# A change to a kernel

A Trainium2 kernel in raw Bass. Each change is traced through the code before it is run; then its result is given, and at the end why.

## The inputs

From the reference program:

~~~python
kernel_name = 'mk_prb_d1_jaxref_r8_b8db9f'
~~~

The reference program's inputs, by name, type and shape:

~~~text
L0_attn_x: float32 [4, 512, 256]
L0_attn_Wq: float32 [256, 256]
L0_attn_Wk: float32 [256, 16]
L0_attn_Wv: float32 [256, 16]
L0_attn_Wo: float32 [256, 256]
L0_attn_bo: float32 [256]
L0_ffn_router_w: float32 [256, 64]
L0_ffn_router_bias: float32 [64]
L0_ffn_wg: float32 [64, 256, 64]
L0_ffn_wu: float32 [64, 256, 64]
L0_ffn_wd: float32 [64, 64, 256]
L0_ffn_swg: float32 [2, 256, 256]
L0_ffn_swu: float32 [2, 256, 256]
L0_ffn_swd: float32 [2, 256, 256]
~~~

## The kernel

This version passes the check below. Parts that the changes do not touch are left out, as marked.

~~~python
import itertools
from contextlib import ExitStack
import numpy as np
import concourse.bass as bass
from concourse import mybir
B, L, D = 4, 512, 256
H, HD = 16, 16
ROT = HD // 4
WINDOW = 64
ROPE_BASE = 10000.0
MASKED = -1.0e9
E, F, TOPK = 64, 64, 4
S, HS = 2, 256
P = 128
NT = B * L // P
TPB = L // P
NC = D // P
QB = P // WINDOW
NBLK = NT * TOPK + E - 1
GS = 4
NGRP = -(-NBLK // GS)
NQK = (H + 1) * HD
NPROJ = NQK + HD + E
# ... lines 24 to 34 left out
WE = 2 * NC * F
# ... lines 36 to 38 left out
def layout_constants():
# ... lines 40 to 44 left out
    f32 = {
        "ident": np.eye(P),
        "cos": rows(np.cos(theta)),
        "sin": rows(np.sin(theta)),
        "ends": np.tile(P * np.arange(E), (P, 1)),
# ... lines 50 to 83 left out
SEMAPHORES = (
    "x0 x1 x2 x3 edges picks c32 router wproj c16 bias scattered wsh wshd wo v1_0 v1_1 v1_2 v1_3 placed0 placed1 bo base_stored "
    "w0 w1 w2 w3 w4 w5 w6 w7 wdn0 wdn1 wdn2 wdn3 wdn4 wdn5 wdn6 wdn7 acc0 acc1 acc2 acc3 xrow0 xrow1 xrow2 xrow3 xrow4 xrow5 xrow6 xrow7 y0 y1 out "
    "x_T kvr proj q_T k_T by_query max_T by_key weighted o_T a_T shared projected g_T up down "
    "totals ranked expert_row attended "
    "root normed_act xT_out logit proj_q kv_out expo q_part q_out exp aT th gT_out silu y_out "
    "stats moments var scaled rs normed biased route member totals_read rank_read slots rows "
    "q_left diag wslice shifted gate k_out k_near o_out max mpart max_out rden a_tok ah hs h y_out_dve gT_dve expert_read with_x based sum "
    "v_fill fill prep roped k_split weights down_weights x_bo "
).split() + [f"fetched{T}" for T in range(NT - 1)] + [f"last_fetched{k}" for k in range(TOPK)]
# ... lines 94 to 109 left out
def build(nc, x, Wq, Wk, Wv, Wo, bo, router_w, router_bias, wg, wu, wd, swg, swu, swd, c32, c16, edges, w32, w16, out):
# ... lines 111 to 113 left out
    ctx = ExitStack()
    s = {n: ctx.enter_context(nc.semaphore("s_" + n)) for n in SEMAPHORES}
    def sb(name, shape, dt=f32):
        return ctx.enter_context(nc.sbuf_tensor(name, shape, dt))
    def in_steps(v, *dims):
        return bass.AP(v.tensor, v.offset, [list(v.ap[0])] + [list(d) for d in dims])
    psum = ctx.enter_context(nc.psum_tensor("bank", [P, 8 * 512], f32))
    bank = [psum[:, i * 512:(i + 1) * 512] for i in range(8)]
    cf, cb = sb("cf", [P, c32.shape[1]]), sb("cb", [P, c16.shape[1]], bf16)
    xnT = sb("xnT", [P, NC, NT * P])
    wall = sb("wall", [P, E * WE])
    wdn = sb("wdn", [P, E * P])
    xall = sb("xall", [P, NT * TOPK * D])
    spare = sb("spare", [P, 5760])
    bias_sb = sb("bias_sb", [P, E])
    slot_i, y_row = sb("slot_i", [P, NT, TOPK], i32), sb("y_row", [P, NT, TOPK], i32)
    gate = sb("gate", [P, NT, TOPK])
    wslice = sb("wslice", [1, 3, P], i32)
    small = sb("small", [P, 1152])
    unread = sb("unread", [P, 1])
    base_d = nc.dram_tensor("base_d", (NT, P, D), f32, kind="Internal").ap()
    xs_d = nc.dram_tensor("xs_d", (NT * P * TOPK, D), f32, kind="Internal").ap()
    y_d = nc.dram_tensor("y_d", (NBLK * P, D), f32, kind="Internal").ap()
    k32, k16 = columns(cf, w32), columns(cb, w16)
    ident, identb = k32["ident"], k16["identb"]
# ... lines 139 to 144 left out
    total, ends, starts, cmp = sm.take(E), sm.take(E), sm.take(2 * E), sm.take(E)
# ... lines 146 to 151 left out
    EG = 8
    GW = EG * WE
    x_b = x.rearrange("b (t p) d -> b p t d", p=P)
    xio = Region(wall[:, 6 * GW:])
    x_in = [xio.take(TPB * D).rearrange("p (t d) -> p t d", d=D) for _ in range(B)]
    early = Region(spare)
    x_n = [early.take(TPB * D).rearrange("p (t d) -> p t d", d=D) for _ in range(B)]
    ar = Region(xall)
# ... lines 160 to 171 left out
    SCORES_AT = ar.o // D
# ... lines 173 to 178 left out
    a_tok = ar.take(D)
# ... lines 180 to 184 left out
    wo_sb = ar.take(NC * D).rearrange("p (c d) -> p c d", c=NC)
    rt = Region(wdn)
    logit = rt.take(NT * E).rearrange("p (t e) -> p t e", e=E)
    biased = rt.take(NT * (E + TOPK)).rearrange("p (t e) -> p t e", e=E + TOPK)
    left_over = rt.take(NT * (E + TOPK)).rearrange("p (t e) -> p t e", e=E + TOPK)
    assert rt.o >= 3 * EG * P
    member = rt.take(NT * E, bf16).rearrange("p (t e) -> p t e", e=E)
    lifted = rt.take(NT * E).rearrange("p (t e) -> p t e", e=E)
    expo = rt.take(NT * E).rearrange("p (t e) -> p t e", e=E)
    pos8 = rt.take(NT * 8).rearrange("p (t k) -> p t k", k=8)
    gate8 = rt.take(NT * 8).rearrange("p (t k) -> p t k", k=8)
    expert, gate_of = [rt.take(NT * TOPK).rearrange("p (t k) -> p t k", k=TOPK) for _ in range(2)]
    kN = rt.take(3 * NQG * P, bf16).rearrange("p (a u n) -> p a u n", a=3, u=NQG)
    near_of = lambda T: 0 if T % TPB == 0 else 1 + (T - T // TPB - 1) % 2
    bo_sb = rt.take(D)
    same = rt.take(NT * TOPK * TOPK).rearrange("p (t k i) -> p t k i", k=TOPK, i=TOPK)
    NX, NW = 8, 4
    rg = Region(spare)
    wcur = [rg.take(WE) for _ in range(NW)]
# ... lines 204 to 212 stand in the diff
    picks = yb[0][0:MROWS * NQG, 0:2, :].rearrange("p j d -> p (j d)").bitcast(bf16).rearrange("p (u n) -> p u n", n=P)
    aTb = yb[1][:, 0, :].rearrange("p (c n) -> p c n", c=NC)
    ob = yb[1][:, 1, :]
    XB = NT * TOPK
    x_half = [xall[:, c * P:] for c in range(NC)]
    wall_v = wall[:, :].rearrange("p (e n) -> p e n", n=WE)
    wdn_v = wdn[:, :].rearrange("p (e d) -> p e d", d=P)
    GN = GT * P
    af = Region(xall)
    wsh = af.take(NC * 2 * S * HS).rearrange("p (c g n f) -> p c g n f", c=NC, g=2, n=S)
    wshd = af.take(FC * D).rearrange("p (k d) -> p k d", k=FC)
    LATE_AT = af.o // D + E - 1
    acc = af.take(NT * D).rearrange("p (t d) -> p t d", t=NT)
    ACC_AT = af.o // D + E - 1
    hs = [af.take(FC * GN).rearrange("p (k n) -> p k n", k=FC) for _ in range(2)]
    th, ah = [af.take(GN) for _ in range(2)], [af.take(GN) for _ in range(2)]
    yk = wall[:, 0:NT * TOPK * D].rearrange("p (t k d) -> p t k d", t=NT, k=TOPK)
# ... lines 230 to 234 left out
    LOADS = {"wproj": 3 * 16, "wsh": 2 * S * 16, "wo": 4 * 16, "w": 2 * NC * 16, "wdn": 2 * 16}
# ... lines 236 to 238 left out
    def shared_units():
        for i in range(NHID):
            yield "hidden", i
# ... lines 242 to 247 left out
    shared_bank = lambda T: bank[5 + T % 2][:, 0:D]
    FETCH_FIRST = 4
    SUM_FIRST = (10, 11, 12)
    FIRST = 10
# ... lines 252 to 255 left out
    NORM = ((0,), (1,), (2, 3))
    on_act = lambda T: T % TPB >= TPB // 2
    ready = lambda T: (s["normed_act" if on_act(T) else "normed"], T // TPB * (TPB // 2) + T % (TPB // 2) + 1)
    AHEAD = (2,)
    LATE_TILES = (((3,), (), (4, 5), (6,)), ((7,), (), (), (8,))) + tuple(((), (), (t,), ()) for t in range(9, NT))
    late_tile = lambda T, i: LATE_TILES[T][i] if T < len(LATE_TILES) else ()
    proj_bank = lambda T: bank[5 if T in (4, 6) else 7]
    KVR = P
    KV_AT = 2
    kvr_of = lambda T: psum[:, KV_AT * 512 + T * KVR:KV_AT * 512 + (T + 1) * KVR]
    kvr_of_tiles = lambda lo, hi: psum[:, KV_AT * 512 + lo * KVR:KV_AT * 512 + hi * KVR].rearrange("p (t n) -> p t n", n=KVR)
    BUSY = 18
    in_group = lambda G: range(G * GS, min((G + 1) * GS, NBLK))
    up_bank_of = lambda G: bank[1 + G % 2]
# ... lines 270 to 276 stand in the diff
        wide_reader = []
        def wide_free():
            if wide_reader:
                sem, n = wide_reader[-1]
                pe.wait_ge(sem, n)
        def small_free():
            if small_reader:
                sem, n = small_reader[-1]
                pe.wait_ge(sem, n)
        def transpose_x(T):
            b, t = divmod(T, TPB)
            if T == 0:
                pe.wait_ge(s["c32"], 16)
            sem, n = ready(T)
# ... lines 291 to 293 left out
            pe.transpose(bank[T % 2][:, 0:P], x_n[b][:, t, 0::NC], ident)
            pe.transpose(bank[T % 2][:, P:2 * P], x_n[b][:, t, 1::NC], ident).then_inc(s["x_T"], 1)
        def keys_and_logits(T):
# ... lines 297 to 300 left out
            for c in range(NC):
                ins = pe.matmul(kvr_of(T)[:, 0:2 * HD + E], xnT[:, c, T * P:(T + 1) * P], wproj[:, c, H * HD:],
# ... lines 303 to 313 left out
        def project(T):
# ... lines 315 to 319 left out
            elif T == 6:
# ... lines 321 to 415 left out
        def tokens(T):
            pe.wait_ge(s["o_out"], T + 1)
            small_free()
            for g in range(4):
                ins = pe.transpose(small_bank[:, g * P:(g + 1) * P], oT[:, g, :], ident)
            ins.then_inc(s["o_T"], 1)
            small_reader.append((s["a_tok"], T + 1))
        def attention(T):
            pe.wait_ge(s["a_tok"], T + 1)
            for c in range(NC):
                ins = pe.transpose(small_bank[:, c * P:(c + 1) * P], a_tok[:, c * P:(c + 1) * P], ident)
            ins.then_inc(s["a_T"], 1)
            small_reader.append((s["aT"], T + 1))
        def project_out(T):
            if T == 0:
                pe.wait_ge(s["wo"], LOADS["wo"])
            pe.wait_ge(s["aT"], T + 1)
            wide_free()
            for c in range(NC):
                ins = pe.matmul(bank[7][:, 0:D], aTb[:, c, :], wo_sb[:, c, :], start=c == 0, stop=c == NC - 1)
            ins.then_inc(s["attended"], 1)
            wide_reader.append((s["with_x"], T + 1))
        def totals():
            small_free()
            for i in range(2):
                pe.wait_ge(s["member"], i + 1)
                for t in range(8):
                    ins = pe.matmul(small_bank[:, i * E:(i + 1) * E], k16["ones"], member[:, 8 * i + t, :],
# ... lines 444 to 446 left out
        def rank(i):
# ... lines 448 to 452 left out
            ranks = bank[2 + i][:, :].rearrange("p (t e) -> p t e", e=E)
            pe.matmul(ranks, k16["before"], here, start=True, stop=False, skip_group_check=True)
            for t in range(7):
                pe.matmul(ranks[:, t + 1:, :], k16["ones"], member[:, 8 * i + t, :].unsqueeze(1).to_broadcast([P, 7 - t, E]),
# ... lines 457 to 463 left out
        def hidden(i, half):
            g, k = divmod(i, FC)
            ex, f0 = divmod(k * P, HS)
            if half == 0:
                if i == 0:
                    pe.wait_ge(s["wsh"], LOADS["wsh"])
                if i == 2:
                    pe.wait_ge(s["y_out"], 2 * NGRP - 2)
                    pe.wait_ge(s["y_out_dve"], 2)
                if i >= 3:
                    pe.wait_ge(s["hs"], i - 2)
            for c in range(NC):
                ins = pe.matmul((gate_bank(i), up_bank(i))[half], wsh[:, c, half, ex, f0:f0 + P],
                                xnT[:, c, g * GN:(g + 1) * GN], start=c == 0, stop=c == NC - 1)
            if half == 1:
                ins.then_inc(s["shared"], 1)
        def shared():
            for kind, i in shared_units():
                if kind == "hidden":
                    if i > 0:
                        hidden(i, 0)
                        hidden(i, 1)
# ... lines 486 to 496 left out
        def turn(b):
            pe.wait_ge(s[f"xrow{b % NX}"], (b // NX + 1) * 16)
            if b >= 2:
                sem, n = turned(b - 2)
                pe.wait_ge(sem, n)
            elif b == 0:
                pe.wait_ge(s["max"], XT(NT - 1))
            else:
                pe.wait_ge(s["q_out"], 2 * NT)
            o = turn_bank(b)
            for c in range(NC):
                ins = pe.transpose(o[:, c * P:(c + 1) * P], xrow[b % NX][:, c::NC], ident)
            ins.then_inc(s["g_T"], 1)
        def turns(lo, hi):
            for b in range(lo, hi):
                turn(b)
        block_reg = [[ctx.enter_context(pe.register(f"block{n}_{i}")) for i in range(GS)] for n in range(2)]
        def find(G):
            if G == 0:
                pe.wait_ge(s["wslice"], 1)
            pe.load(block_reg[G % 2], wslice[0:1, 2, G * GS:(G + 1) * GS])
        def up(i):
            G, j = divmod(i, GS)
            if i == GS:
                pe.wait_ge(s["exp"], XT(NT - 1))
            if i < XB:
                sem, n = turned(i)
                pe.wait_ge(sem, n)
            pe.wait_ge(s["weights"], i + 1)
            o = pe.snap(block_reg[G % 2][j], min_val=0, max_val=(XB - 1) * D)
            for c in range(NC):
                ins = pe.matmul(up_bank_of(G)[:, j * P:(j + 1) * P], wcur[i % NW][:, c * 2 * F:(c + 1) * 2 * F],
                                x_half[c][:, bass.ds(o, P)], start=c == 0, stop=c == NC - 1)
            ins.then_inc(s["up"], 1)
        def ups(G):
            for i in in_group(G):
                up(i)
        def down(G):
            if G == 0:
                pe.wait_ge(s["o_out"], NT)
                pe.wait_ge(s["exp"], XT(NT - 1))
            if G == 1:
                pe.wait_ge(s["aT"], NT)
                pe.wait_ge(s["with_x"], NT)
            pe.wait_ge(s["h"], G + 1)
            pe.wait_ge(s["down_weights"], in_group(G).stop)
            if G >= 2:
                pe.wait_ge(s["y_out"], 2 * (G - 1))
            for i in in_group(G):
                j = i % GS
                for half, o in enumerate(y_banks(G)):
                    rows64 = slice(half * F, (half + 1) * F)
                    ins = pe.matmul(o[:, j * P:(j + 1) * P], hT[G % 2][rows64, j * P:(j + 1) * P],
                                    down_weights_of(G)[j][rows64, :],
                                    start=True, stop=True)
                    if i == in_group(G).stop - 1:
                        ins.then_inc(s["down"], 1)
# ... lines 554 to 570 left out
        for T in range(NT):
# ... lines 572 to 611 left out
            if 1 < T < NT - 1:
                project_out(T - 2)
# ... lines 614 to 617 left out
        project_out(NT - 3)
        turns(0, 2)
        scores(NT - 1, 1, 0)
        tokens(NT - 2)
        scores(NT - 1, 1, 1)
        weigh(NT - 1, 0)
        turns(2, 4)
        weigh(NT - 1, 1)
        attention(NT - 2)
        turns(4, 6)
        project_out(NT - 2)
        tokens(NT - 1)
        find(0)
        up(0)
        up(1)
        turns(6, 8)
        up(2)
# ... lines 635 to 657 stand in the diff
        act.dma_start(cf[:, :], c32).then_inc(s["c32"], 16)
        act.dma_start(wproj[:, :, NQK + HD:], rows(router_w)).then_inc(s["router"], 16)
        def root(n):
            ts = slice(NORM[n][0] * TPB, (NORM[n][-1] + 1) * TPB)
            act.wait_ge(s["var"], n + 1)
            act.activation(newt[:, ts], var[:, ts], ACT.Sqrt).then_inc(s["root"], 1)
        def normalize(T):
            b, t = divmod(T, TPB)
            n = min(b, 2)
            act.wait_ge(s["scaled"], 2 * n + 2)
            act.activation(x_n[b][:, t, :], x_in[b][:, t, :], ACT.Identity, bias=newt[:, T:T + 1],
                           scale=rstd[:, T:T + 1]).then_inc(s["normed_act"], 1)
        def copy_xT(T):
            act.wait_ge(s["x_T"], T + 1)
            act.activation(xnT[:, :, T * P:(T + 1) * P], bank[T % 2][:, 0:D].rearrange("p (c n) -> p c n", c=NC),
# ... lines 673 to 681 left out
        def copy_logits(i):
            act.wait_ge(s["biased"], i + 1)
            act.activation(logit[:, 8 * i:8 * i + 8, :], kvr_of_tiles(8 * i, 8 * i + 8)[:, :, 2 * HD:2 * HD + E],
# ... lines 685 to 710 left out
        def attention(T):
            act.wait_ge(s["a_T"], T + 1)
            if T:
                act.wait_ge(s["attended"], T)
            act.activation(aTb, small_bank[:, 0:D].rearrange("p (c n) -> p c n", c=NC), ACT.Copy).then_inc(s["aT"], 1)
# ... lines 716 to 718 left out
        def shared():
            for i in range(NHID):
                act.wait_ge(s["shared"], i + 1)
                if i >= 2:
                    act.wait_ge(s["ah"], i - 1)
                act.activation(th[i % 2], gate_bank(i), ACT.Tanh, scale=0.5).then_inc(s["th"], 1)
        def turn(b):
            if b == 1:
                act.wait_ge(s["q_left"], 2 * NT)
                act.wait_ge(s["weighted"], QB * (NT - 2))
            elif b == FIRST + 1:
                act.wait_ge(s["k_T"], NT)
                act.wait_ge(s["q_T"], 2 * NT)
                act.wait_ge(s["proj"], NT)
                act.wait_ge(s["weighted"], QB * NT)
            elif b in (SCORES_AT, SCORES_AT + 1):
# ... lines 735 to 740 stand in the diff
            n = len(in_group(G)) * P
            act.wait_ge(s["up"], in_group(G).stop)
            if G:
                act.wait_ge(s["h"], G)
            act.activation(sg[0:F, 0:n], up_bank_of(G)[0:F, 0:n], ACT.Silu).then_inc(s["silu"], 1)
        def copy_y(G):
            n = len(in_group(G))
            act.wait_ge(s["down"], 2 * (G + 1))
            if G == 1:
                act.wait_ge(s["base_stored"], NT * 16)
            if G >= 2:
                act.wait_ge(s[f"y{G % 2}"], G // 2 * 16)
            for half, o in enumerate(y_banks(G)[0:2 if G < NGRP - 2 else 1]):
                act.activation(yb[G % 2][:, 0:n, half * P:(half + 1) * P], o[:, 0:n * P].rearrange("p (j d) -> p j d", d=P),
                               ACT.Copy).then_inc(s["y_out"], 1)
        act.wait_ge(s["v_fill"], 3)
        act.activation(unread[:, :], v1[:, 0, 0:1], ACT.Sqrt)
# ... lines 758 to 796 left out
        for T in range(NT):
# ... lines 798 to 823 left out
            if T == 0:
                act.wait_ge(s["c32"], 16)
                act.activation(unread[:, :], ident[:, 0:1], ACT.Exp)
            if T == EXPONENTS:
                exponents()
        scores(NT - 1, 0, 0)
        scores(NT - 1, 0, 1)
        turn(1)
        scores(NT - 1, 1, 0)
        scores(NT - 1, 1, 1)
        act.activation(unread[:, :], ident[:, 0:1], ACT.Silu)
        turn(3)
        attention(NT - 2)
        turn(5)
        turn(7)
# ... lines 839 to 857 stand in the diff
        def rs(ins):
            rs_n[0] += 1
            ins.then_inc(s["rs"], 1)
            dve.wait_ge(s["rs"], rs_n[0])
        def statistics(b, tiles):
            dve.wait_ge(s[f"x{b}"], 16)
            for t in tiles:
                dve.bn_stats(stats[:, b % 2 * TPB + t, :], x_in[b][:, t, :]).then_inc(s["stats"], 1)
        def moments(b):
            for t in range(TPB):
                dve.wait_ge(s["stats"], b * TPB + t + 1)
                dve.bn_aggr(mv[:, b * TPB + t, :], stats[:, b % 2 * TPB + t, :]).then_inc(s["moments"], 1)
        def variance(n):
            ts = slice(NORM[n][0] * TPB, (NORM[n][-1] + 1) * TPB)
# ... lines 872 to 951 left out
        def add_x(T):
            b, t = divmod(T, TPB)
            dve.wait_ge(s["attended"], T + 1)
            dve.wait_ge(s["x_bo"], T + 1)
            if T:
                dve.wait_ge(s["base_stored"], T * 16)
            dve.tensor_tensor(ob, bank[7][:, 0:D], x_in[b][:, t, :], ALU.add).then_inc(s["with_x"], 1)
        def turn(b):
            if b == 0:
                dve.wait_ge(s["q_part"], 3 * NT)
                dve.wait_ge(s["k_T"], NT)
                dve.wait_ge(s["weighted"], QB * (NT - 2))
            elif b == FIRST:
                dve.wait_ge(s["q_T"], 2 * NT)
                dve.wait_ge(s["proj"], NT)
                dve.wait_ge(s["weighted"], QB * NT)
            elif b in (SCORES_AT, SCORES_AT + 1):
# ... lines 969 to 974 stand in the diff
        def chain(ins):
            route_n[0] += 1
            ins.then_inc(s["route"], 1)
            dve.wait_ge(s["route"], route_n[0])
        over_k = lambda v: v.unsqueeze(2).to_broadcast([P, NT, TOPK])
        def routing():
            dve.wait_ge(s["bias"], 16)
            dve.wait_ge(s["c32"], 16)
            dve.wait_ge(s["c16"], 16)
            chain(dve.memset(biased[:, :, E:], BEYOND))
            for i in range(2):
                ts = slice(8 * i, 8 * i + 8)
                dve.wait_ge(s["kvr"], ts.stop)
                dve.wait_ge(s["kv_out"], 2 * (i + 1))
                dve.tensor_tensor(biased[:, ts, 0:E], kvr_of_tiles(ts.start, ts.stop)[:, :, 2 * HD:2 * HD + E],
                                  bias_sb[:, :].unsqueeze(1).to_broadcast([P, 8, E]), ALU.add).then_inc(s["biased"], 1)
                dve.wait_ge(s["biased"], i + 1)
                for t in range(8 * i, 8 * i + 8):
                    ins = dve.max(top8[:, t, :], biased[:, t, 0:E])
                chain(ins)
                chain(dve.memset(top8[:, ts, TOPK:], BEYOND))
# ... lines 996 to 999 left out
                dve.tensor_tensor(member[:, ts, :], left_over[:, ts, 0:E], biased[:, ts, 0:E],
# ... lines 1001 to 1003 left out
            dve.tensor_copy(starts, small_bank[:, 0:2 * E].rearrange("p (i e) -> p i e", i=2)).then_inc(s["totals_read"], 1)
# ... lines 1005 to 1012 left out
            for i in range(2):
                ts = slice(8 * i, 8 * i + 8)
                dve.wait_ge(s["ranked"], i + 1)
                dve.tensor_tensor(lifted[:, ts, :], bank[2 + i][:, :].rearrange("p (t e) -> p t e", e=E),
                                  starts[:, i, :].unsqueeze(1).to_broadcast([P, 8, E]), ALU.add).then_inc(s["rank_read"], 1)
# ... lines 1018 to 1021 left out
                dve.tensor_scalar(slot_i[:, ts, :], pos8[:, ts, 0:TOPK], -LIFT, None, ALU.add).then_inc(s["slots"], 1)
# ... lines 1023 to 1026 left out
            chain(dve.tensor_scalar(blk_expert, blk_expert, float(E - 1), None, ALU.min))
            chain(dve.tensor_scalar(diag, ident, blk_expert, None, ALU.mult))
            dve.memset(onesf, 1.0).then_inc(s["diag"], 1)
            yield
            for i in range(4):
# ... lines 1032 to 1035 left out
                if i == 1:
                    dve.wait_ge(s["logit"], 2)
                    chain(dve.tensor_reduce(emax, logit, AX.X, ALU.max))
                    dve.tensor_tensor(expo, logit, emax.unsqueeze(2).to_broadcast([P, NT, E]),
                                      ALU.subtract).then_inc(s["shifted"], 1)
                    yield
            chain(dve.tensor_copy(expert, arg8[:, :, 0:TOPK]))
            chain(dve.tensor_scalar(pos8[:, :, 0:TOPK], pos8[:, :, 0:TOPK], -LIFT, None, ALU.add))
            dve.scalar_tensor_tensor(y_row[:, :, :], expert, float(P), pos8[:, :, 0:TOPK], ALU.mult,
# ... lines 1045 to 1062 left out
            chain(dve.tensor_copy(gate_of, arg8[:, :, 0:TOPK]))
            by_slot = lambda v: v.unsqueeze(3).to_broadcast([P, NT, TOPK, TOPK])
            by_size = lambda v: v.unsqueeze(2).to_broadcast([P, NT, TOPK, TOPK])
            chain(dve.tensor_tensor(same, by_slot(expert), by_size(gate_of), ALU.is_equal))
            chain(dve.tensor_tensor(same, same, by_size(gate8[:, :, 0:TOPK]), ALU.mult))
# ... lines 1068 to 1078 left out
            chain(dve.tensor_scalar(wslice[0:1, 0, :], erow[0:1, :], float(WE), None, ALU.mult))
            yield
            chain(dve.tensor_scalar(wslice[0:1, 1, :], erow[0:1, :], float(P), None, ALU.mult))
            chain(dve.scalar_tensor_tensor(diag[0:1, :], erow[0:1, :], -1.0, k16["ramp"][0:1, :], ALU.mult, ALU.add))
            chain(dve.tensor_scalar(diag[0:1, :], diag[0:1, :], float(NT * TOPK - 1), None, ALU.min))
            dve.tensor_scalar(wslice[0:1, 2, :], diag[0:1, :], float(D), None, ALU.mult).then_inc(s["wslice"], 1)
        def hidden(G):
            n = len(in_group(G)) * P
            dve.wait_ge(s["silu"], G + 1)
            if G >= 2:
                dve.wait_ge(s["down"], 2 * (G - 1))
            for half in (slice(0, F), slice(F, P)):
                ins = dve.tensor_tensor(hT[G % 2][half, 0:n], up_bank_of(G)[F:P, 0:n], sg[0:F, 0:n], ALU.mult)
            ins.then_inc(s["h"], 1)
        def copy_last_y(G):
            n = len(in_group(G))
            dve.wait_ge(s["down"], 2 * (G + 1))
            dve.wait_ge(s[f"y{G % 2}"], G // 2 * 16)
            dve.tensor_copy(yb[G % 2][:, 0:n, P:2 * P], y_banks(G)[1][:, 0:n * P].rearrange("p (j d) -> p j d", d=P)).then_inc(s["y_out_dve"], 1)
# ... lines 1098 to 1107 left out
        def add_shared(T):
            dve.wait_ge(s[f"acc{T // TPB}"], 16)
            if T in SUM_FIRST:
                dve.wait_ge(s["sum"], TOPK * (T + 1))
            dve.wait_ge(s["projected"], T + 1)
            dve.tensor_tensor(acc[:, T, :], acc[:, T, :], shared_bank(T), ALU.add).then_inc(s["based"], 1)
        def sum_up(T):
# ... lines 1115 to 1119 left out
            if T < NT - 1:
                dve.wait_ge(s[f"fetched{T}"], TOPK * 16)
            for k in range(TOPK):
                if T == NT - 1:
                    dve.wait_ge(s[f"last_fetched{k}"], 16)
                if k:
                    dve.wait_ge(s["sum"], TOPK * T + k)
# ... lines 1127 to 1152 left out
        next(route)
        leave(1, 0)
        next(route)
# ... lines 1156 to 1158 left out
        next(route)
        for T in range(NT):
            steps = route_at(T)
# ... lines 1162 to 1168 left out
            for _ in range(steps[0]):
                next(route, None)
            maxima(T, 1)
            split(T)
            for _ in range(steps[1]):
                next(route, None)
# ... lines 1175 to 1177 left out
            for _ in range(steps[2]):
                next(route, None)
            if T + 1 < NT:
                near(T + 1)
            if T:
                output(T - 1)
            if T > 1 and T < NT - 1:
                add_x(T - 2)
        turn(0)
        add_x(NT - 3)
        tokens(NT - 2)
        turn(2)
        output(NT - 1)
        turn(4)
        add_x(NT - 2)
        tokens(NT - 1)
# ... lines 1194 to 1210 stand in the diff
            if i >= FC:
                add_shared(i - FC)
                sum_up(i - FC)
        shared_hidden(NHID - 2)
        sum_up(10)
        shared_hidden(NHID - 1)
        sum_up(11)
        add_shared(10)
        add_shared(11)
        sum_up(12)
        add_shared(12)
        add_shared(13)
        sum_up(13)
        add_shared(14)
        add_shared(15)
        sum_up(14)
        sum_up(15)
    def gpsimd(pool):
# ... lines 1229 to 1273 left out
            yield
            prep(pool.tensor_tensor(rope[1], x12, over(k32["sin"]), ALU.mult))
            yield
            pool.tensor_tensor(x12[:, :, 0], rope[0][:, :, 0], rope[1][:, :, 1], ALU.subtract)
            yield
            pool.tensor_tensor(x12[:, :, 1], rope[0][:, :, 1], rope[1][:, :, 0], ALU.add).then_inc(s["roped"], 1)
            yield
        def scatter():
            pool.wait_ge(s["normed"], NT // 2)
            pool.wait_ge(s["normed_act"], NT // 2)
            for T in range(NT):
                b, t = divmod(T, TPB)
                pool.wait_ge(s["slots"], T // (NT // 2) + 1)
                for k in range(TOPK):
# ... lines 1288 to 1322 stand in the diff
            pool.wait_ge(s["normed"], (b + 1) * TPB // 2)
            pool.wait_ge(s["normed_act"], (b + 1) * TPB // 2)
            for t in range(TPB):
                pool.tensor_tensor(x_in[b][:, t, :], x_in[b][:, t, :], bo_sb, ALU.add).then_inc(s["x_bo"], 1)
        def rotate_whole(T):
            for _ in rotate(T):
                pass
        add_bias(0)
        rotate_whole(0)
        prepare_k(0)
        rotate_whole(1)
        prepare_k(1)
        prepare_k(2)
        rotate_whole(2)
        rotate_whole(3)
        prepare_k(3)
        rotate_whole(4)
        for b in range(1, B):
            add_bias(b)
        slots = scatter()
        for T in range(NT):
            pieces = rotate(T + TPB) if 0 < T < NT - TPB else iter(())
            if T:
                for i in range(SCATTERED_AT(T)):
                    if i < 2:
                        pool.wait_ge(s["by_query"], PER_T * T + 2 * i + 2)
                    elif i == 2:
                        pool.wait_ge(s["by_key"], PER_T * (T - 1) + 3)
                    else:
                        pool.wait_ge(s["weighted"], QB * (T - 1) + i - 2)
                    next(slots, None)
# ... lines 1354 to 1367 stand in the diff
            pool.indirect_dma_start(out=yk[:, T, k, :], out_offset=None, in_=of,
                                    in_offset=bass.IndirectOffsetOnAxis(ap=y_row[:, T, k:k + 1], axis=0)
                                    ).then_inc(s[f"fetched{T}" if T < NT - 1 else f"last_fetched{k}"], 16)
        pool.wait_ge(s["y0"], NGRP // 2 * 16)
        for T in range(FETCH_FIRST):
            fetch(T, TOPK - 1, y_d[0:(NGRP - 1) * GS * P])
        pool.wait_ge(s["y1"], NGRP // 2 * 16)
        for T in range(NT):
            if T:
                pool.wait_ge(s["shared"], T + 1)
            for k in range(TOPK - 1 if T < FETCH_FIRST else TOPK):
                fetch(T, k, y_d)
    def sync(sp):
        def load_x(b):
            sp.dma_start(x_in[b], x_b[b]).then_inc(s[f"x{b}"], 16)
        def load_experts(groups):
            for i in groups:
                for half in range(2):
                    es = slice(i * EG + half * EG // 2, i * EG + (half + 1) * EG // 2)
                    for g, w in enumerate((wg, wu)):
# ... lines 1388 to 1422 left out
        def load_down(groups):
            for j in groups:
                es = slice(j * EG, (j + 1) * EG)
                if j == E // EG - 2:
                    sp.wait_ge(s["by_key"], XT(NT - 1))
                for h in range(2):
                    sp.dma_start(wdn_v[h * F:(h + 1) * F, es],
                                 wd[es, :, h * P:(h + 1) * P].rearrange("e f d -> f e d")).then_inc(s[f"wdn{j}"], 16)
# ... lines 1431 to 1438 left out
        def store_base(T):
            sp.wait_ge(s["with_x"], T + 1)
            sp.dma_start(base_d[T], ob).then_inc(s["base_stored"], 16)
        def load_block(b):
            if b == 0:
                sp.wait_ge(s["scattered"], NT * TOPK * 16)
                sp.wait_ge(s["gate"], 1)
            if b == NX // 2:
                sp.wait_ge(s["wslice"], 1)
            if b >= NX:
                sp.wait_ge(s["g_T"], b - NX + 1)
            sp.dma_start(xrow[b % NX], xs_d[b * P:(b + 1) * P, :]).then_inc(s[f"xrow{b % NX}"], 16)
        def load_blocks(lo, hi):
            for b in range(lo, hi):
                load_block(b)
# ... lines 1454 to 1459 left out
        for T in range(NT):
            if T == NT - 1:
                sp.wait_ge(s["scattered"], NT * TOPK * 16)
                sp.dma_start(b16_bits(picks.rearrange("p u n -> p (u n)")),
                             edges[0:MROWS * NQG, H * P + 2 * NQG * P:]).then_inc(s["picks"], 16)
                load_blocks(0, NX)
                sp.wait_ge(s["with_x"], 3 * TPB)
                last_group = load_experts((EG - 1,))
                next(last_group)
                next(last_group)
# ... lines 1470 to 1479 left out
            if T == NEXT_DOWN_AT:
                sp.wait_ge(s["gate"], 1)
                loads = load_down(range(3, E // EG - 2))
            if DOWN_AT <= T < DOWN_AT + 3:
                next(first_down)
                next(first_down)
            for _ in range(2 if T < NT - 1 else 0):
                next(loads, None)
            if 1 < T < NT - 1:
                store_base(T - 2)
        load_blocks(NX, 10)
        store_base(NT - 3)
        load_blocks(10, 14)
        store_base(NT - 2)
        loads = load_down(range(E // EG - 2, E // EG))
        for b in (14, 16):
            next(loads)
            next(loads)
            load_blocks(b, b + 2)
        def store_y(G):
            n = len(in_group(G))
            if G < NGRP - 2:
                sp.wait_ge(s["y_out"], 2 * (G + 1))
            else:
                sp.wait_ge(s["y_out"], 2 * (NGRP - 2) + G - (NGRP - 2) + 1)
                sp.wait_ge(s["y_out_dve"], G - (NGRP - 2) + 1)
            sp.dma_start(y_d[G * GS * P:(G * GS + n) * P, :].rearrange("(j p) d -> p j d", p=P),
                         yb[G % 2][:, 0:n, :]).then_inc(s[f"y{G % 2}"], 16)
        def load_late():
            sp.wait_ge(s["up"], LATE_AT)
            for g, w in enumerate((swg, swu)):
                for n in range(S):
                    sp.dma_start(wsh[:, :, g, n, :], rows(w[n])).then_inc(s["wsh"], 16)
                    yield
            sp.dma_start(wshd, swd.rearrange("s (k p) d -> p (s k) d", p=P)).then_inc(s["wshd"], 16)
            yield
        def load_base():
            sp.wait_ge(s["up"], ACC_AT)
            for b in range(B):
                ts = slice(b * TPB, (b + 1) * TPB)
# ... lines 1520 to 1540 stand in the diff
            sp.wait_ge(s["sum"], TOPK * (T + 1))
            sp.wait_ge(s["based"], T + 1)
            sp.dma_start(out_t[T], acc[:, T, :]).then_inc(s["out"], 16)
        sp.wait_ge(s["out"], NT * 16)
    sync(nc.sync)
    tensor(nc.tensor)
    scalar(nc.scalar)
    vector(nc.vector)
    gpsimd(nc.gpsimd)
    ctx.close()
_INS = ["x", "Wq", "Wk", "Wv", "Wo", "bo", "router_w", "router_bias", "wg", "wu", "wd", "swg", "swu", "swd"]
def kernel(**inputs):
    import concourse.bacc as bacc
    from concourse.bass_utils import run_bass_kernel_spmd
    nc = bacc.Bacc("TRN2", target_bir_lowering=False, num_devices=1)
# ... lines 1556 to 1560 left out
    out = nc.dram_tensor("out_0", (B, L, D), mybir.dt.float32, kind="ExternalOutput").ap()
# ... lines 1562 to 1564 left out
~~~

## The check

Each version is built for the chip and then run in the instruction-level simulator with its race detector on. The run must end, and the outputs must be finite and agree with the reference within bounds. A version can fail by a data race, a semaphore race, a deadlock, NaN or inf, wrong values, a read of memory that it has not written, or a refusal by the build. The simulator fills memory that was never written with NaN and refuses most reads of bytes that still belong to an earlier tile.

## Change 1, to the kernel above

~~~diff
--- before.py
+++ after.py
@@ -204,9 +204,10 @@
     used_up = Region(small)
     xrow = [rg.take(D) for _ in range(NX // 2)] + [used_up.take(D) for _ in range(NX // 2)]
     dcur = [used_up.take(P), rg.take(P)] + [cb[:, 2 * i * P:2 * (i + 1) * P].bitcast(f32) for i in range(2)]
-    OTHER_DOWN = NT * TOPK // GS + 1
     dcur_late = [x[:, h * P:(h + 1) * P] for x in xrow[0:2] for h in range(2)]
-    down_weights_of = lambda G: dcur_late if G >= OTHER_DOWN and (G - OTHER_DOWN) % 2 == 0 else dcur
+    dcur_early = [xall[:, (NT * TOPK - 2) * D + i * P:(NT * TOPK - 2) * D + (i + 1) * P] for i in range(GS)]
+    LAST_EARLY = (NT * TOPK - 2 - 10) // (2 * GS) * 2 - 1
+    down_weights_of = lambda G: dcur if G % 2 == 0 else dcur_early if G <= LAST_EARLY else dcur_late
     sg = rg.take(GS * P)
     hT = [rg.take(GS * P) for _ in range(2)]
     yb = [rg.take(GS * D).rearrange("p (j d) -> p j d", d=D) for _ in range(2)]
@@ -270,7 +271,8 @@
     y_banks = lambda G: ((bank[3], bank[5]), (bank[6], bank[7]))[G % 2]
     turn_bank = lambda b: bank[4 * (b % 2)]
     turned = lambda b: (s["gT_dve"] if b % 2 == 0 else s["gT_out"], b // 2 + 1)
-    turns_of = lambda G: [[b for b in range(4 * G + 6 + 2 * k, 4 * G + 8 + 2 * k) if b < XB] for k in range(2)]
+    PAIRS = (NGRP - 2) // 2
+    turns_of = lambda k: [[b for b in range(FIRST + 2 * GS * k + 2 * j, FIRST + 2 * GS * k + 2 * j + 2) if b < XB] for j in range(4)]
     stack_bank = lambda T: bank[4 if T else 7]
     def tensor(pe):
         small_reader = []
@@ -635,23 +637,25 @@
         up(3)
         attention(NT - 1)
         turns(8, FIRST)
-        for G in range(1, NGRP + 1):
-            if G == NGRP - 1:
-                hidden(0, 0)
-                down(G - 1)
-            if G < NGRP:
+        for k in range(PAIRS):
+            behind = turns_of(k)
+            for n, G in enumerate((2 * k + 1, 2 * k + 2)):
                 find(G)
-                ups(G)
-            if G == 1:
-                project_out(NT - 1)
-            for b in turns_of(G)[0]:
-                turn(b)
-            if G == NGRP:
-                hidden(0, 1)
-            if G != NGRP - 1:
-                down(G - 1)
-            for b in turns_of(G)[1]:
-                turn(b)
+                for j, i in enumerate(in_group(G)):
+                    up(i)
+                    if j % 2:
+                        for b in behind[2 * n + j // 2]:
+                            turn(b)
+                if G == 1:
+                    project_out(NT - 1)
+            down(2 * k)
+            down(2 * k + 1)
+        hidden(0, 0)
+        down(NGRP - 2)
+        find(NGRP - 1)
+        ups(NGRP - 1)
+        hidden(0, 1)
+        down(NGRP - 1)
         pe.wait_ge(s["with_x"], NT)
         shared()
     def scalar(act):
@@ -735,6 +739,8 @@
                 act.wait_ge(s["by_key"], XT(NT - 1))
                 act.wait_ge(s["a_T"], NT)
                 act.wait_ge(s["attended"], NT)
+            elif b == XB - 1:
+                act.wait_ge(s["down"], 2 * (LAST_EARLY + 1))
             act.wait_ge(s["g_T"], b + 1)
             act.activation(xall[:, b * D:(b + 1) * D], turn_bank(b)[:, 0:D], ACT.Copy).then_inc(s["gT_out"], 1)
         def silu(G):
@@ -839,19 +845,20 @@
         silu(0)
         attention(NT - 1)
         turn(9)
-        for G in range(1, NGRP + 1):
-            if G == NGRP - 1:
-                copy_y(G - 1)
-            if G < NGRP:
+        for k in range(PAIRS):
+            behind = turns_of(k)
+            for n, G in enumerate((2 * k + 1, 2 * k + 2)):
+                for b in behind[2 * n][1:]:
+                    turn(b)
                 silu(G)
-            for b in turns_of(G)[0][1:]:
-                turn(b)
-            if G != NGRP - 1:
-                copy_y(G - 1)
-            for b in turns_of(G)[1][1:]:
-                turn(b)
-            if G == NGRP - 1:
-                act.activation(unread[:, :], ident[:, 0:1], ACT.Tanh)
+                for b in behind[2 * n + 1][1:]:
+                    turn(b)
+            copy_y(2 * k)
+            copy_y(2 * k + 1)
+        copy_y(NGRP - 2)
+        silu(NGRP - 1)
+        act.activation(unread[:, :], ident[:, 0:1], ACT.Tanh)
+        copy_y(NGRP - 1)
         shared()
     def vector(dve):
         rs_n = [0]
@@ -969,6 +976,8 @@
                 dve.wait_ge(s["by_key"], XT(NT - 1))
                 dve.wait_ge(s["a_T"], NT)
                 dve.wait_ge(s["attended"], NT)
+            elif b == XB - 2:
+                dve.wait_ge(s["down"], 2 * (LAST_EARLY + 1))
             dve.wait_ge(s["g_T"], b + 1)
             dve.tensor_copy(xall[:, b * D:(b + 1) * D], turn_bank(b)[:, 0:D]).then_inc(s["gT_dve"], 1)
         route_n = [0]
@@ -1194,17 +1203,18 @@
         turn(6)
         hidden(0)
         turn(8)
-        for G in range(1, NGRP + 1):
-            if G == 1:
+        for k in range(PAIRS):
+            behind = turns_of(k)
+            for b in behind[0][:1] + behind[1][:1]:
+                turn(b)
+            hidden(2 * k + 1)
+            if k == 0:
                 add_x(NT - 1)
-            for b in turns_of(G)[0][:1]:
+            for b in behind[2][:1] + behind[3][:1]:
                 turn(b)
-            if G == NGRP - 1:
-                copy_last_y(G - 1)
-            if G < NGRP:
-                hidden(G)
-            for b in turns_of(G)[1][:1]:
-                turn(b)
+            hidden(2 * k + 2)
+        copy_last_y(NGRP - 2)
+        hidden(NGRP - 1)
         copy_last_y(NGRP - 1)
         for i in range(NHID - 2):
             shared_hidden(i)
@@ -1288,35 +1298,32 @@
                     pool.indirect_dma_start(out=xs_d, out_offset=bass.IndirectOffsetOnAxis(ap=slot_i[:, T, k:k + 1], axis=0),
                                             in_=x_n[b][:, t, :], in_offset=None).then_inc(s["scattered"], 16)
                     yield
-        expert_reg, down_reg = [[ctx.enter_context(pool.register(f"{what}{i}")) for i in range(GS)] for what in ("expert", "down")]
-        def pick_weights(G):
-            if G == 0:
-                pool.wait_ge(s["wslice"], 1)
-                pool.wait_ge(s["scattered"], NT * TOPK * 16)
-            pool.load(expert_reg, wslice[0:1, 0, G * GS:(G + 1) * GS])
-            for i in in_group(G):
+        expert_reg, down_reg = [[ctx.enter_context(pool.register(f"{what}{i}")) for i in range(2 * GS)] for what in ("expert", "down")]
+        def find(what, regs, steps):
+            pool.load(regs[0:len(steps)], wslice[0:1, what, steps.start:steps.stop])
+        def pick_weights(steps):
+            for n, i in enumerate(steps):
                 if i < E and i % EG == 0:
                     pool.wait_ge(s[f"w{i // EG}"], LOADS["w"])
                 if i >= NW:
                     pool.wait_ge(s["up"], i - NW + 1)
-                o = pool.snap(expert_reg[i % GS], min_val=0, max_val=(E - 1) * WE)
+                o = pool.snap(expert_reg[n], min_val=0, max_val=(E - 1) * WE)
                 pool.tensor_copy(wcur[i % NW].rearrange("p (c g f) -> p c g f", c=NC, g=2),
                                  wall[:, bass.ds(o, WE)].rearrange("p (g c f) -> p c g f", c=NC, g=2)).then_inc(s["weights"], 1)
-        def pick_down(G):
+        def pick_down(G, regs):
             if G == 0:
                 pool.wait_ge(s["max_T"], NT)
-            elif G < OTHER_DOWN:
-                pool.wait_ge(s["down"], 2 * G)
-            elif G == OTHER_DOWN:
-                pool.wait_ge(s["g_T"], XB)
+            elif G == 1:
+                pool.wait_ge(s["attended"], NT)
             else:
                 pool.wait_ge(s["down"], 2 * (G - 1))
-            pool.load(down_reg, wslice[0:1, 1, G * GS:(G + 1) * GS])
-            for i in in_group(G):
+            if G == LAST_EARLY + 2:
+                pool.wait_ge(s["g_T"], XB - NX + 2)
+            for n, i in enumerate(in_group(G)):
                 if i < E and i % EG == 0:
                     pool.wait_ge(s[f"wdn{i // EG}"], LOADS["wdn"])
-                o = pool.snap(down_reg[i % GS], min_val=0, max_val=(E - 1) * P)
-                pool.tensor_copy(down_weights_of(G)[i % GS], wdn[:, bass.ds(o, P)]).then_inc(s["down_weights"], 1)
+                o = pool.snap(regs[n], min_val=0, max_val=(E - 1) * P)
+                pool.tensor_copy(down_weights_of(G)[n], wdn[:, bass.ds(o, P)]).then_inc(s["down_weights"], 1)
         pool.wait_ge(s["c32"], 16)
         def add_bias(b):
             pool.wait_ge(s["bo"], 16)
@@ -1354,14 +1361,22 @@
                     next(pieces, None)
         for _ in slots:
             pass
-        pick_weights(0)
-        for G in range(1, NGRP + 1):
-            if G == 1:
-                pick_down(0)
-            if G < NGRP:
-                pick_weights(G)
-            if G > 1:
-                pick_down(G - 1)
+        pool.wait_ge(s["wslice"], 1)
+        pool.wait_ge(s["scattered"], NT * TOPK * 16)
+        find(0, expert_reg, in_group(0))
+        pick_weights(in_group(0))
+        for k in range(PAIRS):
+            steps = range(in_group(2 * k + 1).start, in_group(2 * k + 2).stop)
+            find(0, expert_reg, steps)
+            pick_weights(steps)
+            find(1, down_reg, range(in_group(2 * k).start, in_group(2 * k + 1).stop))
+            pick_down(2 * k, down_reg[0:GS])
+            pick_down(2 * k + 1, down_reg[GS:])
+        find(1, down_reg, range(in_group(NGRP - 2).start, NBLK))
+        pick_down(NGRP - 2, down_reg[0:GS])
+        find(0, expert_reg, in_group(NGRP - 1))
+        pick_weights(in_group(NGRP - 1))
+        pick_down(NGRP - 1, down_reg[GS:])
         pool.wait_ge(s["weights"], NBLK)
         pool.wait_ge(s["rows"], 1)
         def fetch(T, k, of):
@@ -1520,21 +1535,32 @@
                 sp.dma_start(acc[:, ts, :], base_d[ts].rearrange("t p d -> p t d")).then_inc(s[f"acc{b}"], 16)
                 yield
         late, base = load_late(), load_base()
-        for G in range(1, NGRP + 1):
-            for bs in turns_of(G):
-                for b in bs:
-                    if b + NX < XB:
-                        load_block(b + NX)
-            if G == 1:
-                store_base(NT - 1)
-            if G < 3:
-                next(last_group)
-            store_y(G - 1)
-            for i in range(GS * G, GS * (G + 1)):
+        def later(G):
+            for i in in_group(G):
                 if i > LATE_AT + 2 and i % 2:
                     next(late, None)
                 if i > ACC_AT + 2 and i % 4 == 0:
                     next(base, None)
+        for k in range(PAIRS):
+            for j, bs in enumerate(turns_of(k)):
+                for b in bs:
+                    if b + NX < XB:
+                        load_block(b + NX)
+                if j == 0 and k:
+                    store_y(2 * k - 1)
+                    later(2 * k - 1)
+                    later(2 * k)
+            if k == 0:
+                store_base(NT - 1)
+                next(last_group)
+                next(last_group)
+            store_y(2 * k)
+        store_y(2 * PAIRS - 1)
+        later(2 * PAIRS - 1)
+        later(2 * PAIRS)
+        store_y(NGRP - 2)
+        later(NGRP - 1)
+        store_y(NGRP - 1)
         for _ in late:
             pass
         for T in range(NT):
~~~

### Trace

1. The hunks, in order.
- Down weights: `OTHER_DOWN` goes. `dcur_early` arrives in `xall` x-blocks 62 and 63, with `LAST_EARLY`. Even groups use `dcur`, odd groups use `dcur_early` and later `dcur_late`.
- `turns_of` becomes per pair; `PAIRS` is new.
- `tensor`: the loop runs two groups of ups, then two downs.
- `scalar` and `vector` turns: block 63 and block 62 wait on `down`.
- `scalar` main loop: turns, `silu` and `copy_y` in pairs.
- `vector` main loop: turns and `hidden` in pairs.
- `gpsimd`: 8 registers per kind; `pick_weights` takes 8 steps; `pick_down` has new waits and order.
- `sync`: stores and late loads regrouped.

2. Constants. NT = 16, NBLK = 64 + 63 = 127, NGRP = 32, XB = 64, PAIRS = 15. Pair k has ups of 2k+1 and 2k+2, then downs of 2k and 2k+1. Ups cover 0, 1..30, 31. Downs cover 0..29, 30, 31. `turns_of(0)` is 10..17; `turns_of(6)` is 58..63 with an empty fourth list; from k = 7 all four lists are empty. `LAST_EARLY` = 52//8*2-1 = 11.

3. `dcur_early`: are its bytes free both ways? Its columns are 15872..16383 of `xall`, whose width is 64*256 = 16384, so it fits. First write: `pick_down(1)` after `pe`'s `attended` reaches 16, the last `project_out`, which follows the attention chain and the last read of `wo_sb`. Group 3 waits `down` >= 4, so group 1 is read out. Turns 62 and 63 overwrite the columns after `s["down"], 2 * (LAST_EARLY + 1)` = 24, that is down(11). PE issues down(11) at the end of k = 5 and turn(62) in k = 6, so this wait cannot cycle. up(i) waits for `turned(i)` while i < 64, so a block is not read before its turn if the offset rule keeps x-block <= i; the ramp-minus-expert line does, as expert numbers are not negative. Closed.

4. `dcur_late` and `dcur`. Group 13 is the first late group: `s["g_T"], XB - NX + 2` = 58, and `xrow[0]`, `xrow[1]` are last read by turns 56 and 57. Closed. Even groups wait `down` >= 2*(G-1), so group G-2 has finished with `dcur`. Closed.

5. Does the first pair deadlock? Pool picks weights 4..11, with step 11 waiting `up` >= 8; PE runs up(4)..up(11) before down(0), so each advances the other. pick_down(1) waits `attended` 16, issued by PE after group 1's ups. DVE runs turn 10, turn 12, hidden(1), add_x(15), turn 14, turn 16, hidden(2); hidden(2) waits `down` >= 2, from down(0), which needs only `h` >= 1. ACT's copy_y(1) waits `base_stored` 256; SP issues store_base(15) after loads whose highest wait is `g_T` >= 18, turn 17, before down(0). No cycle. At k = 1, SP stores group 1 after loads of blocks 26 and 27 (`g_T` 19 and 20), early in PE's pair. Closed.

6. The up banks. `up_bank_of = lambda G: bank[1 + G % 2]`, two banks. Writer: `up`. Readers: ACT `silu(G)` and DVE `hidden(G)`, the latter ending with `h`. Before the change, up(G+1) followed down(G-1), whose `pe.wait_ge(s["h"], G + 1)` meant hidden(G-1) had released the bank. Now pair k writes group 2k+2 into group 2k's bank, and the last `h` wait before it is in down(2k-1): `h` >= 2k, which covers groups up to 2k-1 only. Hidden(2k) is not covered by that wait. Does something else cover it?

7. k = 0: group 2 overwrites group 0's bank 1. up(8) waits `turned(8)`, and DVE issues turn(8) after hidden(0). The Trainium skill states that the VectorE queue is strict FIFO. Covered by that wait.

8. k = 1: group 4 (blocks 16..19) overwrites group 2. DVE issued turn(16) before hidden(2), so `turned(16)` does not help. But PE issues turn(20) after up(15), waiting `turned(18)`, and DVE's turn(18) comes after hidden(2). Covered. At k = 6, group 14 overwrites group 12: turn(60) waits `turned(58)`, after hidden(12) on DVE. Also covered, only through turns.

9. k = 7: no turns remain. PE has finished down(12) and down(13), the latter waiting `h` >= 14, meaning hidden(0)..hidden(13). It then runs up(60)..up(63) into bank 2, group 13's, which is safe. Then up(64)..up(67), group 16, go into bank 1, which holds group 14. What orders this after hidden(14)?
- up(60)..up(63) wait `turned(60..63)`. DVE issues turn(62) and then hidden(14); ACT issues turn(63) and then silu(14). Both turns precede the reads.
- up(64) has no `turned` wait, since `if i < XB` is false.
- `weights` >= 65 comes from Pool, whose step 64 waits `up` >= 61, after pick_down(13) with `down` >= 24 and `g_T` >= 58. None follows hidden(14).
- down(13)'s `y_out` >= 24 is copy_y(11), from ACT's k = 5, before silu(14).
- `find` waits only for `wslice` at G = 0.

`h` >= 15 is first waited in down(14), after up(67). The bodies of `up`, `find` and `down` are printed whole, so no hidden wait exists there.

10. Could the timing be implied? hidden(14) itself waits `down` >= 26, down(12), so it starts only once PE is through down(12). PE then proceeds to down(13), up(60..63) and up(64) with no signal back. Pool's eight copies make up(64) late in practice, but that is speed, not order. The same opening recurs for every k = 7..14, with both silu(2k) and hidden(2k) exposed. A TensorE write with a VectorE or ScalarE read of the same bank and quadrants is what the Trainium skill's PSUM page calls a bank collision, which must be guarded by semaphore.

11. Remaining places. hT: hidden(G) waits `down` >= 2*(G-1), so buffer reuse is safe. y banks: down(G) waits `y_out` for G-2; copy_y(2k) and copy_y(2k+1) come before the next pair's downs. The last group: up(31) uses bank 2, group 29, released by down(29)'s `h` >= 30. `wcur` reuse is held by `up`. No space growth: `dcur_early` is a view.

12. Forecast: the schedule runs to an end and would probably give right numbers, but from k = 7 the write of group 2k+2 into its up bank is not ordered with ACT's and DVE's reads of group 2k. The vanished turns were the only edge. A race detector should report a data race on bank 1, first at group 16 against group 14.

Verdict before the run: it fails with a data race (chance of passing: 10 in 100).

### Result

The version failed with a data race.

~~~text
PsumBankConflict: PSUM bank conflict (core 0): PE WRITE(bank) and the earlier Activation READ(bank) both use PSUM bank 1, partitions 0-31, and nothing orders them: the earlier instruction is Activation instruction #286 and engine PE is only synchronized with Activation instructions through #285.
Prior Instruction I-5516 : ACT Activation wait:S[s_h]>=14 out=[dt.float32@spare_set+2176:[[5760, 64], [1, 512]]] in=[dt.float32@bank_set+512:[[4096, 64], [1, 512]], 0, 1, 0] func=ActivationFunctionType.Silu  update:S[s_silu]++1
Current Instruction I-3528 :  PE Matmult out=[dt.float32@bank_set+512:[[4096, 128], [1, 128]]] in=[dt.float32@xall_set:R[PE_tmp_3526][[16384, 128], [1, 128]], dt.float32@spare_set:[[5760, 128], [1, 128]]] start_tensor_calc=True stop_tensor_calc=False tile_size=(128, 128) tile_position=(0, 0) 
~~~

## Trying a fix

Steps 9 and 10 found this fault. The message's Activation #286, with wait `s_h` >= 14, is `silu(14)` reading bank 1; the PE Matmult is `up(64)`, group 16's first write there. The repair must make group G wait until `hidden(G - 2)` has incremented `h`.

~~~diff
--- before.py
+++ after.py
@@ -520,4 +520,6 @@
         def up(i):
             G, j = divmod(i, GS)
+            if j == 0 and G >= 2:
+                pe.wait_ge(s["h"], G - 1)
             if i == GS:
                 pe.wait_ge(s["exp"], XT(NT - 1))
~~~

`h` >= G - 1 means `hidden(G - 2)` is over, and it waited for `silu(G - 2)`, so both readers have left the bank. The wait cannot cycle: for G = 2k+2, hidden(2k) needs `down` >= 2*(2k-1), issued before pair k, and turns PE issued earlier. Group 31's wait is already implied by down(29). No space is added. The remaining risk is a second fault the first one hid, in the regrouped loads or in left-out lines. Chance of passing: 88 in 100.

The patched version passed the check.

The pass confirms that the added wait orders these bank accesses and that the pairs run to an end with values within bounds; the patched version was not run on a chip. It cures the fault. For odd groups, and for even groups up to 14, earlier waits already gave this order. What it gives up is starting even groups from 16 while `silu(G - 2)` or `hidden(G - 2)` still reads the bank. The printed lines show no other place to mend.

## Why change 1 failed

The deciding rule is the Trainium skill's PSUM page: TensorE writing and ScalarE reading one bank and quadrant need a semaphore. It says hardware does not arbitrate, so overlap on a chip would raise `PSUM_COLLISION` and can corrupt reads (not run).

Before the change the loop ran `down(G - 1)` before `ups(G + 1)`. For that argument the wait `pe.wait_ge(s["h"], G + 1)` in `down` asks for a count of G, so group G-1's readers had finished with the bank.

The trace in hindsight. Step 9 decided it. Steps 6 to 8 correctly show which turns hid the gap earlier.

One false detail is in step 10: "Pool's eight copies make up(64) late". `up(64)` waits for `weights` 65, and Pool's steps in that pair begin at 60, so five copies, 60 to 64, precede it. Another is in step 5: `down(0)` does not need "only `h` >= 1", since `down` at G = 0 also waits for `o_out`, `exp` and `down_weights` 4; the runs got past it all the same.

Step 12's "would probably give right numbers" is a guess about the failing version, which stopped at the conflict; the patched version's pass does not settle it. Step 3's offset rule and the place of `wo_sb` partly rest on left-out lines. The absence of a deadlock in step 5 holds in the patched version, which ran to its end.

To carry over. When a loop is regrouped so that a PSUM bank's next writer moves ahead of the instruction whose wait released the bank, recount that wait for every pair, above all the first pair in which other interleaved work, here the turns, has run out.
